# A change to a kernel

A Trainium2 kernel in raw Bass. Each change is traced through the code before it is run; then its result is given, and at the end why.

## The inputs

The reference program's inputs, by name, type and shape:

~~~text
x: float32 [64, 256, 256]
ctx_768: float32 [64, 77, 192]
L0_xattn_Wq: float32 [256, 512]
L0_xattn_Wk: float32 [192, 512]
L0_xattn_Wv: float32 [192, 512]
L0_xattn_Wo: float32 [512, 256]
L0_xattn_bo: float32 [256]
L0_ffn_sim_matrix: float32 [256, 16]
L0_ffn_gates: float32 [16]
L0_ffn_q_proj: float32 [16, 256, 64]
L0_ffn_k_proj: float32 [16, 256, 64]
L0_ffn_v_proj: float32 [16, 256, 64]
L0_ffn_o_proj: float32 [16, 64, 256]
~~~

## The kernel

This version passes the check below. Parts that the changes do not touch are left out, as marked.

~~~python
import concourse.bass as bass
from concourse import mybir
from concourse.alu_op_type import AluOpType as ALU
from contextlib import ExitStack
F32 = mybir.dt.float32
F32R = mybir.dt.float32r
U32 = mybir.dt.uint32
ACT = mybir.ActivationFunctionType
AX = mybir.AxisListType
def xattn_moe_kernel(nc, x, ctx_in, Wq, Wk, Wv, Wo, bo, sim_matrix, gates, q_proj, k_proj, v_proj, o_proj, out, rw_dram):
    B, T, C = x.shape
    NC, DC = ctx_in.shape[1:]
    P = 128
    NT = T // P
    CC = C // P
    INNER = Wq.shape[1]
    D = 64
    H = INNER // D
    HC = INNER // P
    GB = 3
    GROUPS = (B + GB - 1) // GB
    KEYS = GB * NC
    KP = KEYS + KEYS % 2
    TK = KP // 2
    HN = H * NC
    PC = (HN + P - 1) // P
    REST = HN - (PC - 1) * P
# ... lines 28 to 36 left out
    A_ORDER = ("E0", "S0", "S1", "S2", "S3", "E1", "E2", "PT0", "PT1", "PT2", "E3", "M1", "XT", "M2", "M3", "Y", "L1", "L2")
    A_BANKS = 3
    JOBS = ({"E0": ("k", 3), "E1": ("g", 5), "E2": ("v", 0), "E3": ("g", 6), "M1": ("g", 7), "M2": ("v", 1), "L1": ("u", 0),
             "L2": ("u", 1)},
            {"E0": ("v", 2), "E1": ("u", 2), "E2": ("u", 3), "E3": ("u", 4), "M1": ("u", 5), "M2": ("v", 3), "M3": ("ct", 0),
             "L1": ("u", 6), "L2": ("u", 7)},
            {"E0": ("k", 0), "E1": ("k", 1), "E2": ("g", 0), "E3": ("g", 1), "M1": ("g", 2), "M2": ("k", 2), "L1": ("g", 3),
             "L2": ("g", 4)})
# ... lines 45 to 52 stand in the diff
    C_QK, C_S, C_PT, C_PV = 0, 1, 2, 3
    assert B_FILLS % B_BANKS == 0
# ... lines 55 to 64 left out
    def at(per_batch, n, which):
        return per_batch * n + which + 1
    def on(n):
        return 0 <= n < B
    def job(i, slot):
        if slot not in JOBS[i % 3] or i < -1:
            return None
# ... lines 72 to 79 stand in the diff
                if b * NC < k1 and (b + 1) * NC > k0]
    def first_rows(f):
        pieces = []
        for b, j0, j1, row in u_rows(f):
# ... lines 84 to 88 left out
    FIRST_Dblock = 6
    first_stores = [1] * H + [len(first_rows(f)) + sum(b > 0 for b, *rest in u_rows(f)) for f in range(H)]
    def first_stored(before):
        return [16 * sum(first_stores[s] for s in range(before) if s % FIRST_Dblock == k) for k in range(FIRST_Dblock)]
    es = ExitStack()
    with es:
# ... lines 95 to 98 left out
        def sem(name):
            return es.enter_context(nc.semaphore(name))
# ... lines 101 to 119 left out
        x2_tiles = [x2_first, *[late_tiles[:, k * NT * C:(k + 1) * NT * C].rearrange("p (t c) -> p t c", t=NT) for k in range(2)]]
# ... lines 121 to 128 left out
        ct = sb("ct", [TK, 2, 2 * P])
        xT = split("xT", [P, CC, T])
# ... lines 131 to 133 left out
        draft = sb("draft", [P, 2, 4 * C], F32R)
# ... lines 135 to 139 left out
        pT = [w_[:, :].rearrange("p (a b) -> p a b", a=PC) for w_ in (pT_hi, pT_lo)]
# ... lines 141 to 170 left out
        p2T = [mixs[1][:, 2 * k:2 * k + 2, :].rearrange("p a b -> p (a b)")[:, 0:3 * P].rearrange("p (a b) -> p a b", a=3)
# ... lines 172 to 177 stand in the diff
        def bank_a(slot):
            return banks_a[A_ORDER.index(slot) % A_BANKS]
        def first_bank(kind, f):
            return banks_a[OPENING.index((kind, f)) % A_BANKS]
        def bank_job(gm, kind, f):
            if kind == "ct":
# ... lines 184 to 196 stand in the diff
            return banks_c[{C_QK: 1, C_S: 0, C_PT: 1, C_PV: 0}[fill]]
        bank_rT, bank_y2 = banks_c[0], banks_c[1]
        xt_fill, xt_hi, xt_evac = sem("xt_fill"), sem("xt_hi"), sem("xt_evac")
        s_fill = sem("s_fill")
        pt_fill, pt_hi, pt_evac = sem("pt_fill"), sem("pt_hi"), sem("pt_evac")
        y_fill, y_evac = sem("y_fill"), sem("y_evac")
        ct_fill, ct_hi, ct_evac = sem("ct_fill"), sem("ct_hi"), sem("ct_evac")
        kv_fill, kv_hi, kv_evac = sem("kv_fill"), sem("kv_hi"), sem("kv_evac")
# ... lines 205 to 211 stand in the diff
        rT_fill, y2_fill, y2_evac = sem("rT_fill"), sem("y2_fill"), sem("y2_evac")
        c_fill, c_hi, c_evac = sem("c_fill"), sem("c_hi"), sem("c_evac")
        x_in, ct_in, y_out = sem("x_in"), sem("ct_in"), sem("y_out")
        ln_stats = [sem(f"ln_stats{k}") for k in (1, 2)]
        ln_var = [sem(f"ln_var{k}") for k in (1, 2)]
        ln_pow = [sem(f"ln_pow{k}") for k in (1, 2)]
        ln_done = [sem(f"ln_done{k}") for k in (1, 2)]
        rn_step = sem("rn_step")
        xb_ready = sem("xb_ready")
        s_max_ready, p_exp, p_sum_ready, p_ready = sem("s_max_ready"), sem("p_exp"), sem("p_sum_ready"), sem("p_ready")
        top_ready, idx_ready = sem("top_ready"), sem("idx_ready")
        pool_step = sem("pool_step")
        g_ready, e_ready, w_ready, w_sum_ready = sem("g_ready"), sem("e_ready"), sem("w_ready"), sem("w_sum_ready")
        rw_ready, qkv_ready, v2_ready = sem("rw_ready"), sem("qkv_ready"), sem("v2_ready")
# ... lines 226 to 228 left out
        consts, wt_in, wt_hi, wt_ready = sem("consts"), [sem(f"wt_in{k}") for k in range(3)], sem("wt_hi"), sem("wt_ready")
# ... lines 230 to 284 left out
                            wo2_rows[:, k * EP // 2:(k + 1) * EP // 2, :], EP // 2) for k in range(2)],
# ... lines 286 to 292 stand in the diff
        block = es.enter_context(nc.Block())
        @block.sync
        def _(sp):
            def load_x(n):
                if n:
                    sp.wait_ge(xb_ready, at(1, n - 1, 0))
                    sp.wait_ge(ln_done[0], at(NT, n - 1, NT - 1))
                sp.dma_start(xt[:, :, :], x[n, :, :].rearrange("(t p) c -> p t c", p=P)).then_inc(x_in, 16)
            def load_ctx(gm):
                if gm:
                    sp.wait_ge(ct_fill, at(1, gm - 1, 0))
                rows = ctx_in[GB * gm:min(GB * gm + GB, B), :, :].rearrange("b k d -> (b k) d")
                for k in range(2):
                    keys = slice(k * TK, min((k + 1) * TK, rows.shape[0]))
                    count = keys.stop - keys.start
                    if count > 0:
                        sp.dma_start(ct[0:count, k, 0:DC], rows[keys, :]).then_inc(ct_in, 16)
# ... lines 310 to 322 stand in the diff
                        sp.dma_start(uo[p0:p0 + count, chunk, :, :].rearrange("p l c -> p (l c)").bitcast(F32),
                                     src[row:row + count, e * 2 * C:(e + 1) * 2 * C].bitcast(F32)).then_inc(out_sem, 16)
                for b, k0, k1, row in u_rows(f):
                    if gm or b:
                        sp.dma_start(u_dram[gm, b, :, :].rearrange("(h k) x -> k h x", h=H)[k0:k1, 2 * hc:2 * hc + 2, :],
                                     src[row:row + k1 - k0, :].bitcast(F32).rearrange("p (h x) -> p h x", h=2)
                                     ).then_inc(out_sem, 16)
# ... lines 330 to 337 stand in the diff
                sp.wait_ge(s_fill, at(2 * NT, n - 1, 3))
                sp.dma_start(gq[:, :, :, :, :].rearrange("p a b c d -> p (a b c d)").bitcast(F32), g_dram[gm, b, :, :]).then_inc(g_in, 16)
# ... lines 340 to 347 stand in the diff
                sp.wait_ge(y_fill, at(1, n - 1, 0))
                full = (PC - 1) * P
                sp.dma_start(uo[:, 0:PC - 1, :, :].rearrange("p a b c -> p a (b c)").bitcast(F32),
# ... lines 351 to 353 left out
            def store(n):
                sp.wait_ge(y2_evac, at(1, n, 0))
                sp.dma_start(out[n, :, :].rearrange("(t p) c -> p t c", p=P), y[:, :, :]).then_inc(y_out, 16)
            load_ctx(0)
            def load_weights(pieces):
                for k in pieces:
                    if k >= SLOTS:
                        sp.wait_ge(wt_ready, max(p for p in range(k) if STAGE[p] == STAGE[k]) + 1)
                    for view, src in PIECES[k][0]:
                        sp.dma_start(view(stage[STAGE[k]]), src).then_inc(wt_in[STAGE[k]], 16)
# ... lines 364 to 370 left out
            sp.dma_start(bo_all[:, :], bo.partition_broadcast(P)).then_inc(small_in, 16)
            def step(i):
                def turn(slot):
                    if job(i, slot):
                        gm, kind, f = job(i, slot)
                        if kind == "g":
                            store_g(gm, f)
                        elif kind == "u":
                            store_u(gm, f)
                def weights(at_step, *pieces):
                    if i == at_step:
                        load_weights(pieces)
                if i % 3 == 2 and i // 3 + 3 < GROUPS:
# ... lines 384 to 419 stand in the diff
        @block.tensor
        def _(pe):
            def product(dst, lhs, rhs, start=True, stop=True):
                nc.tensor.matmul(dst, lhs[1], rhs[0], start=start, stop=False)
                nc.tensor.matmul(dst, lhs[0], rhs[1], start=False, stop=False)
                return nc.tensor.matmul(dst, lhs[0], rhs[0], start=False, stop=stop)
            def part(pair, *at_):
                return [t[at_] for t in pair]
            def freed(slot, i):
                for back in range(A_BANKS, 3 * len(A_ORDER), A_BANKS):
                    place = A_ORDER.index(slot) - back
                    held, at_step = A_ORDER[place % len(A_ORDER)], i + place // len(A_ORDER)
                    if held[:2] == "PT":
# ... lines 433 to 458 stand in the diff
                if kind == "ct":
# ... lines 460 to 476 left out
            def weights(n, piece):
                if n == 0:
                    pe.wait_ge(wt_ready, piece + 1)
            def a_xT(n):
                pe.wait_ge(ln_done[0], at(NT, n, NT - 1))
                for cc in range(CC):
                    for t in range(NT):
                        last = nc.tensor.transpose(bank_xt(n)[:, cc * T + t * P:cc * T + (t + 1) * P],
                                                   xn[:, t, cc * P:(cc + 1) * P], ident[:, :])
                last.then_inc(xt_fill, 1)
# ... lines 487 to 492 left out
                        last = nc.tensor.transpose(bank_job(gm, "ct", 0)[:, k * KP + tile * TK:k * KP + tile * TK + count],
                                                   ct[0:count, tile, k * P:(k + 1) * P], ident[0:count, 0:count])
# ... lines 495 to 510 left out
            def j_g(gm, f):
                hc, cc = f // 2, f % 2
# ... lines 513 to 520 left out
            def j_u(gm, f):
                hc, tile = f // 2, f % 2
# ... lines 523 to 530 left out
            def a_s(n, j):
                half, t = j // 2, j % 2
                if j == 0:
                    pe.wait_ge(xt_evac, at(1, n, 0))
                    if n:
                        pe.wait_ge(g_in, 16 * n)
                    else:
                        pe.wait_ge(g_evac, at(H, 0, H - 1))
                for cc in range(CC):
                    last = product(bank_s(n, j)[:, 0:HB * NC].rearrange("p (a b) -> p a b", a=2),
                                   part(xT, slice(None), cc, slice(t * P, (t + 1) * P)),
                                   [gq[:, 2 * half:2 * half + 2, cc, k, :] for k in range(2)], cc == 0, cc == CC - 1)
                last.then_inc(s_fill, 1)
            def a_pT(n, k):
                if k == 0:
                    pe.wait_ge(p_ready, at(2, n, 1))
                for t, chunk in ([(0, c) for c in range(PC - 1)], [(t, PC - 1) for t in range(NT)], [(1, c) for c in range(PC - 1)])[k]:
                    rows, col = (REST, t) if chunk == PC - 1 else (P, chunk)
                    last = nc.tensor.transpose(bank_pt(n, k)[0:rows, col * P:(col + 1) * P],
                                               probs[:, t, chunk * P:chunk * P + rows], ident[:, :])
                last.then_inc(pt_fill, 1)
            def a_y(n, t):
                if t == 0:
# ... lines 554 to 567 stand in the diff
                    last.then_inc(y_fill, 1)
# ... lines 569 to 653 left out
            for k, (kind, f) in enumerate(OPENING):
# ... lines 655 to 667 left out
                    j_g(0, f)
# ... lines 669 to 684 stand in the diff
                def fill(slot, n, fn, *k):
                    if on(n):
                        freed(slot, i)
                        fn(n, *k)
                def turn(slot):
# ... lines 690 to 703 left out
                turn("E0")
# ... lines 705 to 735 stand in the diff
                do(now, b_qkv, 1)
                turn("M3")
                do(now, b_qkv, 2)
# ... lines 739 to 751 left out
        def _(act):
            copy = ACT.Copy
            def split_weights(k):
                hi = PIECES[k][1]
                act.wait_ge(wt_in[STAGE[k]], 16 * loads_before(k))
                nc.scalar.activation(hi, stage[STAGE[k]][:, 0:hi.shape[1]], copy).then_inc(wt_hi, 1)
# ... lines 758 to 762 left out
            def a_xT(n):
                act.wait_ge(xt_fill, at(1, n, 0))
                nc.scalar.activation(xT[0][:, :, :].rearrange("p a b -> p (a b)"), bank_xt(n)[:, :], copy).then_inc(xt_hi, 1)
# ... lines 766 to 779 left out
            def j_k(gm, hc):
                act.wait_ge(kv_fill, at(H, gm, hc))
                if hc >= 2:
                    act.wait_ge(g_fill, at(H, gm, 2 * hc - 3))
                elif gm == 0:
                    act.wait_ge(pad_done, 4)
                else:
                    act.wait_ge(u_fill, at(H, gm - 1, 2 * hc + 5))
                stacks(bank_job(gm, "k", hc), hc % 2, keys)
            def j_v(gm, hc):
                act.wait_ge(kv_fill, at(H, gm, HC + hc))
                if hc < 2:
                    act.wait_ge(g_fill, at(H, gm, 2 * hc + 5))
# ... lines 793 to 810 stand in the diff
                if f >= FIRST_Dblock:
                    act.wait_ge(first_out[slot], first_stored(f)[slot])
                src = bank_job(0, "g", f)[:, 0:2 * KP].rearrange("p (h x) -> p h x", h=2)
                nc.scalar.activation(gq[:, f // 2, f % 2, 0, :].rearrange("p (h k) -> p h k", h=2), src[:, :, 0:NC], copy)
# ... lines 815 to 825 stand in the diff
                    dst = first_dblock[slot][0:TK, :]
                dst = dst.rearrange("p (h l c) -> p l h c", h=2, l=2)
                nc.scalar.activation(dst[:, 0], bank_job(gm, "u", f)[0:TK, :].rearrange("p (h c) -> p h c", h=2), copy).then_inc(u_hi, 1)
            def a_exp(n, j):
                half, t = j // 2, j % 2
                act.wait_ge(s_max_ready, at(2 * NT, n, j))
                for k in range(HB):
                    h = half * HB + k
                    last = nc.scalar.activation(probs[:, t, h * NC:(h + 1) * NC], bank_s(n, j)[:, k * NC:(k + 1) * NC], ACT.Exp,
                                                bias=s_max[:, j, k:k + 1], accum_out=p_sum[:, half, 0, t, k:k + 1])
                last.then_inc(p_exp, 1)
            def a_pT(n, k):
# ... lines 838 to 867 left out
            def ln1_b(n):
                if n:
                    act.wait_ge(xt_fill, at(1, n - 1, 0))
                    act.wait_ge(pt_fill, at(3, n - 1, 2))
                ln_b(0, n, xt, xn)
# ... lines 873 to 878 stand in the diff
            def c_part(n, fill, dst, src):
# ... lines 880 to 893 left out
                                         accum_out=p2_sum[:, 0, t:t + 1]).then_inc(p2_exp, 1)
# ... lines 895 to 900 stand in the diff
                if n:
# ... lines 902 to 905 left out
            def c_rw(n):
# ... lines 907 to 919 left out
            for kind, f in OPENING:
# ... lines 921 to 930 left out
                    j_g(0, f)
# ... lines 932 to 949 stand in the diff
                def turn(slot):
                    if job(i, slot):
                        gm, kind, f = job(i, slot)
# ... lines 953 to 960 left out
                        else:
# ... lines 962 to 1000 stand in the diff
                do(now, b_first, 0)
                do(before, c_pT)
                do(now, b_first, 1)
                turn("L1")
                do(before, c_pv)
                do(before, c_mix, 0)
# ... lines 1007 to 1019 stand in the diff
        def _(dve):
# ... lines 1021 to 1029 left out
            def split_weights(k):
                dve.wait_ge(wt_hi, k + 1 if k < CC else k + 1 - CC)
                for lo, hi, rows, cols in PIECES[k][2]:
                    last = V.tensor_tensor(lo, stage[STAGE[k]][rows, cols], hi.bitcast(F32), ALU.subtract)
                last.then_inc(wt_ready, 1)
# ... lines 1035 to 1058 left out
            def ln1_a(n):
                dve.wait_ge(x_in, 16 * (n + 1))
                ln_a(0, n, xt)
# ... lines 1062 to 1076 left out
            def a_xT(n):
                hi, lo = flat(xT, slice(None), slice(None), slice(None))
                dve.wait_ge(xt_hi, at(1, n, 0))
                V.tensor_tensor(lo, bank_xt(n)[:, :], hi.bitcast(F32), ALU.subtract).then_inc(xt_evac, 1)
# ... lines 1081 to 1095 left out
            def j_v(gm, hc):
                dve.wait_ge(kv_hi, at(H, gm, HC + hc))
                stacks(bank_job(gm, "v", hc), hc % 2, keys)
            def first_g(f):
# ... lines 1100 to 1103 left out
                V.tensor_tensor(dst[:, 1, :, 1:GB], src[:, :, NC:KEYS].rearrange("p h (b k) -> p h b k", b=GB - 1),
                                dst[:, 0, :, 1:GB].bitcast(F32), ALU.subtract).then_inc(g_evac, 1)
            def j_g(gm, f):
                dve.wait_ge(g_hi, at(H, gm, f))
                if gm == 0:
# ... lines 1109 to 1121 stand in the diff
                dve.wait_ge(s_fill, at(2 * NT, n, j))
                V.tensor_reduce(s_max[:, j, :], bank_s(n, j)[:, 0:HB * NC].rearrange("p (a b) -> p a b", a=HB), AX.X, ALU.max,
                                negate=True).then_inc(s_max_ready, 1)
            def a_psum(n, half):
                dve.wait_ge(p_exp, at(2 * NT, n, 2 * half + 1))
                if n:
                    dve.wait_ge(p_ready, at(2, n - 1, half))
                V.reciprocal(p_sum[:, half, 1, :, :], p_sum[:, half, 0, :, :]).then_inc(p_sum_ready, 1)
            def a_pT(n, k):
# ... lines 1131 to 1134 left out
                else:
                    cols = slice(k // 2 * P, (k // 2 + 1) * P)
                    V.tensor_tensor(pT[1][:, 0:PC - 1, cols], bank_pt(n, k)[:, :].rearrange("p (a b) -> p a b", a=PC - 1),
                                    pT[0][:, 0:PC - 1, cols].bitcast(F32), ALU.subtract).then_inc(pt_evac, 1)
# ... lines 1139 to 1145 stand in the diff
                V.tensor_tensor(x2T[1][:, :, t * P:(t + 1) * P], bank_b(B_XT + t)[:, 0:CC * P].rearrange("p (a b) -> p a b", a=CC),
                                x2T[0].bitcast(F32)[:, :, t * P:(t + 1) * P], ALU.subtract).then_inc(b_evac, 1)
# ... lines 1148 to 1213 left out
            def c_y(n):
                dve.wait_ge(y2_fill, at(1, n, 0))
# ... lines 1216 to 1222 stand in the diff
                def turn(slot):
                    if job(i, slot):
                        gm, kind, f = job(i, slot)
# ... lines 1226 to 1233 left out
                        else:
# ... lines 1235 to 1291 stand in the diff
                do(before, c_pT)
                do(now, b_qkv, 2)
                do(now, b_qkv, 3)
                do(before, c_mix, 0)
                do(before, c_mix, 1)
                turn("L1")
                do(now, b_qkv, 4)
# ... lines 1299 to 1311 stand in the diff
            def sim_sums():
# ... lines 1313 to 1330 left out
            for kind, f in OPENING:
# ... lines 1332 to 1349 left out
                    j_g(0, f)
# ... lines 1351 to 1365 stand in the diff
                step(i)
        @block.gpsimd
        def _(pool):
# ... lines 1369 to 1384 left out
            def power(n, k):
                pool.wait_ge(ln_var[k], at(k + 2, n, k + 1))
                m = (k + 1) * NT
                src = pow_in[k][:, :, :].rearrange("p a b -> p (a b)")[:, 0:m]
                dst = pow_out[k][:, :, :].rearrange("p a b -> p (a b)")[:, 0:m]
                if n:
                    pool.wait_ge(ln_done[k], at(NT, n - 1, NT - 1))
                    if k == 1:
                        pool.wait_ge(rn_step, at(3, n - 1, 0))
                G.tensor_tensor(dst, src, expo[:, 0:m], ALU.pow).then_inc(ln_pow[k], 1)
                pool.wait_ge(ln_pow[k], at(1, n, 0))
                G.tensor_tensor(shift[k][:, :], minus[k][:, :], pow_out[k][:, 0, :], ALU.mult).then_inc(ln_shift[k], 1)
# ... lines 1397 to 1444 left out
            def c_v(n):
                pool.wait_ge(qkv_ready, at(NT, n, NT - 1))
                if n:
                    pool.wait_ge(y2_fill, at(1, n - 1, 0))
# ... lines 1449 to 1453 left out
            def a_p(n, half):
                pool.wait_ge(p_sum_ready, at(2, n, half))
                part = probs[:, :, half * HB * NC:(half + 1) * HB * NC].rearrange("p t (h k) -> p t h k", h=HB)
# ... lines 1457 to 1476 stand in the diff
                do(now, b_route_1)
                do(now, b_route_2)
                do(now, b_w)
                do(now, b_rw)
                do(nxt, a_xb)
            power(0, 0)
            a_xb(0)
            pool.wait_ge(sim_norm, 2)
# ... lines 1485 to 1490 stand in the diff
        'L0_ffn_gates', 'L0_ffn_q_proj', 'L0_ffn_k_proj', 'L0_ffn_v_proj', 'L0_ffn_o_proj']
# ... lines 1492 to 1509 left out
~~~

## The check

Each version is built for the chip and then run in the instruction-level simulator with its race detector on. The run must end, and the outputs must be finite and agree with the reference within bounds. A version can fail by a data race, a semaphore race, a deadlock, NaN or inf, wrong values, a read of memory that it has not written, or a refusal by the build. The simulator fills memory that was never written with NaN and refuses most reads of bytes that still belong to an earlier tile.

## Change 1, to the kernel above

~~~diff
--- before.py
+++ after.py
@@ -45,8 +45,8 @@
     SLOT = {job: slot for jobs in JOBS for slot, job in jobs.items()}
     OPENING = (("ct", 0), ("k", 0), ("k", 1), ("g", 0), ("g", 1), ("xT", 0), ("k", 2), ("g", 2), ("g", 3), ("k", 3), ("g", 4),
                ("g", 5), ("v", 0), ("g", 6), ("g", 7), ("s", 0), ("s", 1), ("v", 1), ("s", 2), ("s", 3), ("u", 0), ("u", 1),
-               ("v", 2), ("u", 2), ("u", 3), ("pT", 0), ("pT", 1), ("v", 3), ("pT", 2), ("u", 4), ("u", 5), ("u", 6), ("u", 7),
-               ("ct", 1), ("y", 0))
+               ("v", 2), ("u", 2), ("u", 3), ("pT", 0), ("pT", 1), ("v", 3), ("pT", 2), ("u", 4), ("u", 5), ("xT", 1), ("u", 6),
+               ("u", 7), ("ct", 1), ("s", 4), ("s", 5), ("s", 6), ("s", 7))
     assert len(A_ORDER) % A_BANKS == 0
     B_XT, B_QKV = 0, 2
     B_FILLS, B_BANKS = B_QKV + NT * EP, 3
@@ -72,8 +72,23 @@
         kind, f = JOBS[i % 3][slot]
         gm = i // 3 + (2 if kind == "ct" or i % 3 == 2 else 1)
         return (gm, kind, f) if 1 <= gm < GROUPS else None
-    def stored(gm):
-        return 16 * (H // 2 + H) * (gm - 1)
+    DRAFT = {"E1": 0, "E2": 2, "E3": 3, "M1": 1, "L1": 0, "L2": 1}
+    FIRST_USE = (0, 1, 4, 5)
+    def step_of(gm, kind, f):
+        r = [SLOT[kind, f] in jobs and jobs[SLOT[kind, f]] == (kind, f) for jobs in JOBS].index(True)
+        return 3 * (gm - 1) + r if r < 2 else 3 * (gm - 2) + 2
+    def stored(draft_k, i, slot, itself):
+        count = 0
+        for at_step in range(-1, i + 1):
+            for s in A_ORDER:
+                if at_step == i and s == slot and not itself:
+                    return count
+                if DRAFT.get(s) == draft_k and job(at_step, s):
+                    gm, kind, f = job(at_step, s)
+                    count += {"g": 16, "u": 16 * len(u_rows(f))}.get(kind, 0)
+                if at_step == i and s == slot:
+                    return count
+        return count
     def u_rows(f):
         k0, k1 = (0, TK) if f % 2 == 0 else (TK, KEYS)
         return [(b, max(k0 - b * NC, 0), min(k1 - b * NC, NC), max(b * NC - k0, 0)) for b in range(GB)
@@ -172,6 +187,7 @@
                for k in range(2)]
         first_dblock = [draft[:, 0, :], draft[:, 1, :], *[mixs[k][:, j * EP // 2:(j + 1) * EP // 2, :].rearrange("p a b -> p (a b)")
                                                           for k in range(2) for j in range(2)]]
+        dblock = [first_dblock[k] for k in FIRST_USE]
         banks_a = [es.enter_context(nc.psum_tensor(f"bank_a{k}", [P, 512], F32)) for k in range(A_BANKS)]
         banks_b = [es.enter_context(nc.psum_tensor(f"bank_b{k}", [P, 512], F32)) for k in range(B_BANKS)]
         banks_c = [es.enter_context(nc.psum_tensor(f"bank_c{k}", [P, 512], F32)) for k in range(2)]
@@ -184,13 +200,11 @@
                 return first_bank(kind, gm) if gm < 2 else bank_a(SLOT[kind, f])
             return bank_a(SLOT[kind, f]) if gm else first_bank(kind, f)
         def bank_xt(n):
-            return bank_a("XT") if n else first_bank("xT", 0)
+            return bank_a("XT") if n > 1 else first_bank("xT", n)
         def bank_s(n, j):
-            return bank_a(f"S{j}") if n else first_bank("s", j)
+            return bank_a(f"S{j}") if n > 1 else first_bank("s", 2 * NT * n + j)
         def bank_pt(n, k):
             return bank_a(f"PT{k}") if n else first_bank("pT", k)
-        def bank_y(n):
-            return bank_a("Y") if n else first_bank("y", 0)
         def bank_b(fill):
             return banks_b[fill % B_BANKS]
         def bank_c(fill):
@@ -205,7 +219,7 @@
         g_fill, g_hi, g_evac = sem("g_fill"), sem("g_hi"), sem("g_evac")
         u_fill, u_hi, u_evac = sem("u_fill"), sem("u_hi"), sem("u_evac")
         g_in, u_in = sem("g_in"), sem("u_in")
-        draft_out = [sem(f"draft_out{k}") for k in range(2)]
+        draft_out = [sem(f"draft_out{k}") for k in range(4)]
         first_out = [sem(f"first_out{k}") for k in range(FIRST_Dblock)]
         wq_fill, wq_hi = sem("wq_fill"), sem("wq_hi")
         b_fill, b_hi, b_evac = sem("b_fill"), sem("b_hi"), sem("b_evac")
@@ -286,7 +300,7 @@
         ]
         W_K, W_Q, W_V, W_O, W_QKV, W_O2 = 0, 2, 3, 5, (7, 9, 11, 13), 15
         assert len(PIECES) == W_O2 + 1 and all(piece[1] is None or piece[1].shape[1] <= SP_COLS for piece in PIECES)
-        STAGE = (0, 1, 2, 0, 1, 2, 0, 1, 2, 0, 1, 2, 1, 2, 1, 1)
+        STAGE = (0, 1, 2, 0, 1, 2, 0, 1, 2, 0, 1, 2, 1, 1, 1, 1)
         def loads_before(piece):
             return sum(len(PIECES[k][0]) for k in range(piece + 1) if STAGE[k] == STAGE[piece])
         SPLIT_AFTER = {("k", 1): (W_V,), ("k", 2): (W_O - 1, W_O)}
@@ -310,13 +324,14 @@
                         sp.dma_start(ct[0:count, k, DC:2 * P], rows[keys, P:DC]).then_inc(ct_in, 16)
             def store_g(gm, f):
                 sp.wait_ge(g_evac, at(H, gm, f))
-                b0, src, out_sem = (0, draft[:, f % 2, :], draft_out[f % 2]) if gm else (1, first_dblock[f % FIRST_Dblock], first_out[f % FIRST_Dblock])
+                at_k = DRAFT[SLOT["g", f]]
+                b0, src, out_sem = (0, dblock[at_k], draft_out[at_k]) if gm else (1, first_dblock[f % FIRST_Dblock], first_out[f % FIRST_Dblock])
                 sp.dma_start(g_dram[gm, b0:GB, :, f * 4 * NC:(f + 1) * 4 * NC].rearrange("b p x -> p b x"),
                              src[:, b0 * 4 * NC:GB * 4 * NC].bitcast(F32).rearrange("p (b x) -> p b x", x=4 * NC)
                              ).then_inc(out_sem, 16)
             def store_u(gm, f):
-                hc, slot = f // 2, (H + f) % FIRST_Dblock
-                src, out_sem = (draft[:, f % 2, :], draft_out[f % 2]) if gm else (first_dblock[slot], first_out[slot])
+                hc, slot, at_k = f // 2, (H + f) % FIRST_Dblock, DRAFT[SLOT["u", f]]
+                src, out_sem = (dblock[at_k], draft_out[at_k]) if gm else (first_dblock[slot], first_out[slot])
                 sp.wait_ge(u_evac, at(H, gm, f))
                 if gm == 0:
                     for e, row, chunk, p0, count in first_rows(f):
@@ -330,8 +345,9 @@
             def load_g(n):
                 gm, b = n // GB, n % GB
                 if gm:
-                    for k in range(2):
-                        sp.wait_ge(draft_out[k], stored(gm) + 16 * (H // 2))
+                    for k in range(4):
+                        if stored(k, step_of(gm, "g", H - 1), SLOT["g", H - 1], True):
+                            sp.wait_ge(draft_out[k], stored(k, step_of(gm, "g", H - 1), SLOT["g", H - 1], True))
                 else:
                     for k in range(FIRST_Dblock):
                         sp.wait_ge(first_out[k], first_stored(H)[k])
@@ -340,8 +356,8 @@
             def load_u(n):
                 gm, b = n // GB, n % GB
                 if gm:
-                    for k in range(2):
-                        sp.wait_ge(draft_out[k], stored(gm + 1))
+                    for k in range(4):
+                        sp.wait_ge(draft_out[k], stored(k, step_of(gm, "u", H - 1), SLOT["u", H - 1], True))
                 else:
                     for k in range(FIRST_Dblock):
                         sp.wait_ge(first_out[k], first_stored(2 * H)[k])
@@ -384,36 +400,34 @@
                     load_ctx(i // 3 + 3)
                 if i % 3 == 2 and on(i + 1) and i + 1 > 0:
                     load_u(i + 1)
-                turn("E0")
-                weights(1, 15)
-                if on(i + 2) and i + 2 > 0:
+                if on(i + 2) and i + 2 > 1:
                     load_g(i + 2)
-                weights(-1, 9)
-                weights(0, 12)
+                weights(0, 11)
                 turn("E1")
-                weights(0, 13)
+                weights(1, 14)
                 if on(i - 2):
                     store(i - 2)
                 turn("E2")
+                weights(0, 12)
                 turn("E3")
-                weights(-1, 10)
+                weights(1, 15)
                 turn("M1")
-                weights(-1, 11)
-                weights(0, 14)
-                turn("M2")
+                weights(-1, 9)
                 if i % 3 != 1 and on(i + 2):
                     load_u(i + 2)
                 if on(i + 3):
                     load_x(i + 3)
+                weights(-1, 10)
                 turn("L1")
                 turn("L2")
+                weights(0, 13)
             for f in range(H):
                 store_g(0, f)
             load_x(1)
+            load_g(1)
             for f in range(H):
                 store_u(0, f)
-                if f == 3:
-                    load_weights(range(6, 9))
+            load_weights(range(6, 9))
             for i in range(-1, B + 2):
                 step(i)
             sp.wait_ge(y_out, 16 * B)
@@ -433,26 +447,24 @@
                         if on(at_step + 1) and at_step >= 0:
                             return pe.wait_ge(pt_evac, at(3, at_step + 1, int(held[2])))
                     elif held == "Y":
-                        if on(at_step + 1) and at_step >= 0:
+                        if on(at_step + 1):
                             return pe.wait_ge(y_evac, at(1, at_step + 1, 0))
                     elif held == "XT":
-                        if on(at_step + 2) and at_step >= -1:
+                        if on(at_step + 2) and at_step >= 0:
                             return pe.wait_ge(xt_evac, at(1, at_step + 2, 0))
                     elif held[0] == "S":
-                        if on(at_step + 1) and at_step >= 0:
+                        if on(at_step + 1) and at_step >= 1:
                             return pe.wait_ge(p_exp, at(2 * NT, at_step + 1, int(held[1])))
                     elif job(at_step, held):
                         return taken(*job(at_step, held))
                 return first_taken(*[held for held in OPENING if first_bank(*held) is bank_a(slot)][-1])
             def first_taken(kind, f):
                 if kind == "xT":
-                    pe.wait_ge(xt_evac, at(1, 0, 0))
+                    pe.wait_ge(xt_evac, at(1, f, 0))
                 elif kind == "s":
-                    pe.wait_ge(p_exp, at(2 * NT, 0, f))
+                    pe.wait_ge(p_exp, at(2 * NT, f // (2 * NT), f % (2 * NT)))
                 elif kind == "pT":
                     pe.wait_ge(pt_evac, at(3, 0, f))
-                elif kind == "y":
-                    pe.wait_ge(y_evac, at(1, 0, 0))
                 else:
                     taken(f if kind == "ct" else 0, kind, f)
             def taken(gm, kind, f):
@@ -554,14 +566,14 @@
                     if n:
                         pe.wait_ge(u_in, 32 * n)
                     else:
-                        for k in range(FIRST_Dblock):
-                            pe.wait_ge(first_out[k], first_stored(2 * H)[k])
+                        for s in range(H, 2 * H, 2):
+                            pe.wait_ge(first_out[s % FIRST_Dblock], first_stored(s + 1)[s % FIRST_Dblock])
                     pe.wait_ge(pt_evac, at(3, n, 1))
                 else:
                     pe.wait_ge(pt_evac, at(3, n, 2))
                 for chunk in range(PC):
                     rows = slice(0, REST if chunk == PC - 1 else P)
-                    last = product(bank_y(n)[:, t * C:(t + 1) * C],
+                    last = product(bank_a("Y")[:, t * C:(t + 1) * C],
                                    [w_[rows, chunk, t * P:(t + 1) * P] for w_ in pT],
                                    [uo[rows, chunk, k, :] for k in range(2)], chunk == 0, chunk == PC - 1)
                 if t == NT - 1:
@@ -669,16 +681,14 @@
                 elif kind == "u":
                     j_u(0, f)
                 elif kind == "xT":
-                    a_xT(0)
+                    a_xT(f)
                 elif kind == "s":
-                    a_s(0, f)
-                elif kind == "pT":
+                    a_s(f // (2 * NT), f % (2 * NT))
+                else:
                     a_pT(0, f)
-                else:
-                    a_y(0, 0)
-                    a_y(0, 1)
             def step(i):
-                nxt, ahead, now, before, earlier = i + 2, i + 1 or -1, i, i - 1, i - 2
+                nxt, ahead, now, before, earlier = i + 2, i + 1, i, i - 1, i - 2
+                normed, rows, probs_of = [n if n >= start else -1 for n, start in ((nxt, 2), (ahead, 2), (ahead, 1))]
                 def do(n, fn, *k):
                     if on(n):
                         fn(n, *k)
@@ -705,31 +715,31 @@
                 do(before, c_rT)
                 do(before, b_qkv, 7)
                 do(earlier, c_y, 0)
-                fill("S0", ahead, a_s, 0)
+                fill("S0", rows, a_s, 0)
                 do(before, b_qkv, 8)
-                fill("S1", ahead, a_s, 1)
+                fill("S1", rows, a_s, 1)
                 do(earlier, c_y, 1)
                 do(before, b_qkv, 9)
-                fill("S2", ahead, a_s, 2)
+                fill("S2", rows, a_s, 2)
                 do(before, b_qkv, 10)
-                fill("S3", ahead, a_s, 3)
+                fill("S3", rows, a_s, 3)
                 do(earlier, c_y, 2)
                 do(before, b_qkv, 11)
                 turn("E1")
                 do(earlier, c_y, 3)
                 turn("E2")
                 do(before, b_qkv, 12)
-                fill("PT0", ahead, a_pT, 0)
-                fill("PT1", ahead, a_pT, 1)
+                fill("PT0", probs_of, a_pT, 0)
+                fill("PT1", probs_of, a_pT, 1)
                 do(before, b_qkv, 13)
-                fill("PT2", ahead, a_pT, 2)
+                fill("PT2", probs_of, a_pT, 2)
                 do(before, b_qkv, 14)
                 turn("E3")
                 do(before, b_qkv, 15)
                 do(now, b_xT, 0)
                 do(now, b_xT, 1)
                 turn("M1")
-                fill("XT", nxt, a_xT)
+                fill("XT", normed, a_xT)
                 turn("M2")
                 do(before, c_qk)
                 do(now, b_qkv, 0)
@@ -793,18 +803,24 @@
                 else:
                     act.wait_ge(u_fill, at(H, gm, 2 * hc - 3))
                 stacks(bank_job(gm, "v", hc), hc % 2, keys)
+            def draft_free(gm, kind, f):
+                i, slot = step_of(gm, kind, f), SLOT[kind, f]
+                at_k = DRAFT[slot]
+                if stored(at_k, i, slot, False):
+                    act.wait_ge(draft_out[at_k], stored(at_k, i, slot, False))
+                else:
+                    act.wait_ge(first_out[FIRST_USE[at_k]], first_stored(2 * H)[FIRST_USE[at_k]])
+                if at_k >= 2 and on(i - 2):
+                    act.wait_ge(y2_fill, at(1, i - 2, 0))
+                return dblock[at_k]
             def j_g(gm, f):
-                slot = f % 2
                 act.wait_ge(g_fill, at(H, gm, f))
                 if gm == 0:
                     first_g(f)
                     return
-                if gm == 1 and f < 2:
-                    act.wait_ge(first_out[slot], first_stored(2 * H)[slot])
-                if gm > 1 or f >= 2:
-                    act.wait_ge(draft_out[slot], stored(gm) + 16 * (f // 2))
+                to = draft_free(gm, "g", f)
                 src = bank_job(gm, "g", f)[:, 0:2 * KP].rearrange("p (h x) -> p h x", h=2)[:, :, 0:KEYS]
-                dst = draft[:, slot, 0:GB * 4 * NC].rearrange("p (b l h k) -> p l h b k", b=GB, l=2, h=2)
+                dst = to[:, 0:GB * 4 * NC].rearrange("p (b l h k) -> p l h b k", b=GB, l=2, h=2)
                 nc.scalar.activation(dst[:, 0], src.rearrange("p h (b k) -> p h b k", b=GB), copy).then_inc(g_hi, 1)
             def first_g(f):
                 slot = f % FIRST_Dblock
@@ -815,11 +831,9 @@
                 dst = first_dblock[slot][:, 0:GB * 4 * NC].rearrange("p (b l h k) -> p l h b k", b=GB, l=2, h=2)
                 nc.scalar.activation(dst[:, 0, :, 1:GB], src[:, :, NC:KEYS].rearrange("p h (b k) -> p h b k", b=GB - 1), copy).then_inc(g_hi, 1)
             def j_u(gm, f):
-                slot = f % 2
                 act.wait_ge(u_fill, at(H, gm, f))
                 if gm:
-                    act.wait_ge(draft_out[slot], stored(gm) + 16 * (H // 2) + 32 * (f // 2))
-                    dst = draft[0:TK, slot, :]
+                    dst = draft_free(gm, "u", f)[0:TK, :]
                 else:
                     slot = (H + f) % FIRST_Dblock
                     act.wait_ge(first_out[slot], first_stored(H + f)[slot])
@@ -873,6 +887,8 @@
             def ln2_b(n):
                 if n:
                     act.wait_ge(b_fill, b_at(n - 1, B_XT + 1))
+                else:
+                    act.wait_ge(wt_ready, 9 + 1)
                 if n > 1:
                     act.wait_ge(mix_lo, at(4, n - 2, 1))
                 ln_b(1, n, x2_tiles[n % 3], x2n)
@@ -895,6 +911,7 @@
             def c_pT(n):
                 if n:
                     act.wait_ge(y2_fill, at(1, n - 1, 0))
+                act.wait_ge(draft_out[2], stored(2, n + 1, "E2", True))
                 c_part(n, C_PT, p2T[0][:, :, :].rearrange("p a b -> p (a b)"), bank_c(C_PT)[:, 0:3 * P])
             def c_rT(n):
                 act.wait_ge(rT_fill, at(1, n, 0))
@@ -932,18 +949,21 @@
                 elif kind == "u":
                     j_u(0, f)
                 elif kind == "xT":
-                    a_xT(0)
+                    a_xT(f)
                 elif kind == "s":
-                    a_exp(0, f)
+                    a_exp(f // (2 * NT), f % (2 * NT))
                 elif kind == "pT":
                     a_pT(0, f)
+                    if f == 2:
+                        ln1_b(1)
                 for k in SPLIT_AFTER.get((kind, f), ()):
                     split_weights(k)
                 if (kind, f) == ("k", 3):
                     act.wait_ge(small_in, 48)
                     nc.scalar.activation(half_e[:, :], sig[:, :], ACT.Exp, scale=-1.0).then_inc(sig_step, 1)
             def step(i):
-                nxt, ahead, now, before, earlier = i + 2, i + 1 or -1, i, i - 1, i - 2
+                nxt, ahead, now, before, earlier = i + 2, i + 1, i, i - 1, i - 2
+                normed, rows, probs_of = [n if n >= start else -1 for n, start in ((nxt, 2), (ahead, 2), (ahead, 1))]
                 def do(n, fn, *k):
                     if on(n):
                         fn(n, *k)
@@ -962,39 +982,41 @@
                             j_u(gm, f)
                 turn("E0")
                 do(before, c_rT)
-                do(ahead, a_exp, 0)
-                do(ahead, a_exp, 1)
-                do(ahead, a_exp, 2)
-                do(ahead, a_exp, 3)
-                if i == -1:
-                    split_weights(6)
+                do(rows, a_exp, 0)
+                do(rows, a_exp, 1)
+                do(rows, a_exp, 2)
+                do(rows, a_exp, 3)
+                if i == 0:
+                    split_weights(9)
+                do(now, ln2_b)
+                turn("E1")
+                if i == 0:
+                    split_weights(10)
+                if i == 1:
+                    split_weights(14)
+                turn("E2")
+                do(probs_of, a_pT, 0)
+                do(probs_of, a_pT, 1)
+                do(before, c_rw)
+                do(probs_of, a_pT, 2)
                 if i == 0:
                     split_weights(11)
-                do(now, ln2_b)
-                turn("E1")
+                do(normed, ln1_b)
+                turn("E3")
                 if i == 1:
                     split_weights(15)
-                turn("E2")
-                do(ahead, a_pT, 0)
-                do(ahead, a_pT, 1)
-                do(before, c_rw)
-                do(ahead, a_pT, 2)
-                if i == -1:
-                    split_weights(7)
-                if i == 0:
-                    split_weights(12)
-                do(nxt, ln1_b)
-                turn("E3")
                 do(now, b_xT, 0)
                 do(now, b_xT, 1)
                 turn("M1")
                 if i == -1:
-                    split_weights(8)
+                    split_weights(6)
                 if i == 0:
-                    split_weights(13)
-                do(nxt, a_xT)
+                    split_weights(12)
+                do(normed, a_xT)
                 do(before, c_qk)
                 turn("M2")
+                if i == -1:
+                    split_weights(7)
                 do(before, c_exp)
                 do(now, b_exp)
                 turn("M3")
@@ -1007,13 +1029,11 @@
                 do(before, c_mix, 1)
                 do(before, c_mix, 2)
                 do(before, c_mix, 3)
-                if i == -1:
-                    split_weights(9)
                 if i == 0:
-                    split_weights(14)
+                    split_weights(13)
                 turn("L2")
                 if i == -1:
-                    split_weights(10)
+                    split_weights(8)
             for i in range(-1, B + 2):
                 step(i)
         @block.vector
@@ -1109,13 +1129,12 @@
                     first_g(f)
                     return
                 src = bank_job(gm, "g", f)[:, 0:2 * KP].rearrange("p (h x) -> p h x", h=2)[:, :, 0:KEYS]
-                dst = draft[:, f % 2, 0:GB * 4 * NC].rearrange("p (b l h k) -> p l h b k", b=GB, l=2, h=2)
+                dst = dblock[DRAFT[SLOT["g", f]]][:, 0:GB * 4 * NC].rearrange("p (b l h k) -> p l h b k", b=GB, l=2, h=2)
                 V.tensor_tensor(dst[:, 1], src.rearrange("p h (b k) -> p h b k", b=GB), dst[:, 0].bitcast(F32),
                                 ALU.subtract).then_inc(g_evac, 1)
             def j_u(gm, f):
-                slot = f % 2
                 dve.wait_ge(u_hi, at(H, gm, f))
-                dst = (draft[0:TK, slot, :] if gm else first_dblock[(H + f) % FIRST_Dblock][0:TK, :]).rearrange("p (h l c) -> p l h c", h=2, l=2)
+                dst = (dblock[DRAFT[SLOT["u", f]]] if gm else first_dblock[(H + f) % FIRST_Dblock])[0:TK, :].rearrange("p (h l c) -> p l h c", h=2, l=2)
                 V.tensor_tensor(dst[:, 1], bank_job(gm, "u", f)[0:TK, :].rearrange("p (h c) -> p h c", h=2), dst[:, 0].bitcast(F32),
                                 ALU.subtract).then_inc(u_evac, 1)
             def a_s(n, j):
@@ -1139,7 +1158,7 @@
             def a_y(n):
                 dve.wait_ge(y_fill, at(1, n, 0))
                 dve.wait_ge(xb_ready, at(1, n, 0))
-                V.tensor_tensor(x2_tiles[n % 3][:, :, :].rearrange("p a b -> p (a b)"), bank_y(n)[:, :],
+                V.tensor_tensor(x2_tiles[n % 3][:, :, :].rearrange("p a b -> p (a b)"), bank_a("Y")[:, :],
                                 xb[:, :, :].rearrange("p a b -> p (a b)"), ALU.add).then_inc(y_evac, 1)
             def b_xT(n, t):
                 dve.wait_ge(b_hi, at(NT, n, t))
@@ -1216,7 +1235,8 @@
                 V.tensor_tensor(y[:, :, :].rearrange("p a b -> p (a b)"), bank_y2[:, :],
                                 x2_tiles[n % 3][:, :, :].rearrange("p a b -> p (a b)"), ALU.add).then_inc(y2_evac, 1)
             def step(i):
-                nxt, ahead, now, before, earlier = i + 2, i + 1 or -1, i, i - 1, i - 2
+                nxt, ahead, now, before, earlier = i + 2, i + 1, i, i - 1, i - 2
+                normed, rows, probs_of = [n if n >= start else -1 for n, start in ((nxt, 2), (ahead, 2), (ahead, 1))]
                 def do(n, fn, *k):
                     if on(n):
                         fn(n, *k)
@@ -1235,57 +1255,59 @@
                             j_u(gm, f)
                 do(before, b_qkv, 6)
                 turn("E0")
+                if i == 0:
+                    split_weights(9)
                 do(before, b_qkv, 7)
-                do(ahead, a_s, 0)
+                do(rows, a_s, 0)
                 do(now, ln2_a)
                 do(before, b_qkv, 8)
-                do(ahead, a_s, 1)
+                do(rows, a_s, 1)
                 do(before, b_qkv, 9)
-                do(ahead, a_s, 2)
+                do(rows, a_s, 2)
                 do(before, b_qkv, 10)
-                do(ahead, a_psum, 0)
-                do(ahead, a_s, 3)
+                do(rows, a_psum, 0)
+                do(rows, a_s, 3)
                 do(now, b_norm, 0)
-                do(nxt, ln1_a)
+                do(normed, ln1_a)
                 do(now, b_norm, 1)
-                do(ahead, a_psum, 1)
+                do(rows, a_psum, 1)
                 do(now, b_norm, 2)
-                if i == -1:
-                    split_weights(6)
-                if i == 0:
-                    split_weights(11)
                 do(before, b_qkv, 11)
                 turn("E1")
+                if i == 0:
+                    split_weights(10)
                 if i == 1:
-                    split_weights(15)
+                    split_weights(14)
                 do(earlier, c_y)
                 do(before, b_qkv, 12)
                 turn("E2")
-                do(ahead, a_pT, 0)
-                do(ahead, a_pT, 1)
+                do(probs_of, a_pT, 0)
+                do(probs_of, a_pT, 1)
                 do(before, b_qkv, 13)
-                do(ahead, a_pT, 2)
-                if i == -1:
-                    split_weights(7)
+                do(probs_of, a_pT, 2)
                 if i == 0:
-                    split_weights(12)
+                    split_weights(11)
                 do(before, b_qkv, 14)
                 do(before, b_qkv, 15)
                 turn("E3")
+                if i == 1:
+                    split_weights(15)
                 do(now, b_xT, 0)
                 do(now, b_xT, 1)
                 turn("M1")
                 if i == -1:
-                    split_weights(8)
+                    split_weights(6)
                 if i == 0:
-                    split_weights(13)
-                do(nxt, a_xT)
+                    split_weights(12)
+                do(normed, a_xT)
                 do(now, b_top)
                 do(before, c_qk)
                 do(now, b_index)
                 do(before, c_s)
                 do(before, c_p)
                 turn("M2")
+                if i == -1:
+                    split_weights(7)
                 do(now, b_wsum)
                 do(ahead, a_y)
                 turn("M3")
@@ -1299,13 +1321,11 @@
                 do(before, c_mix, 2)
                 do(before, c_mix, 3)
                 do(now, b_qkv, 5)
-                if i == -1:
-                    split_weights(9)
                 if i == 0:
-                    split_weights(14)
+                    split_weights(13)
                 turn("L2")
                 if i == -1:
-                    split_weights(10)
+                    split_weights(8)
             def sim_squares():
                 dve.wait_ge(small_in, 48)
                 V.tensor_tensor(sim_sq[:, :, :], sim_raw[:, :, :], sim_raw[:, :, :], ALU.mult).then_inc(sim_step, 1)
@@ -1351,15 +1371,17 @@
                 elif kind == "u":
                     j_u(0, f)
                 elif kind == "xT":
-                    a_xT(0)
+                    a_xT(f)
                 elif kind == "s":
-                    a_s(0, f)
-                elif kind == "pT":
+                    a_s(f // (2 * NT), f % (2 * NT))
+                else:
                     a_pT(0, f)
-                else:
-                    a_y(0)
+                    if f == 1:
+                        ln1_a(1)
                 if (kind, f) in (("s", 2), ("u", 0)):
                     a_psum(0, 0 if kind == "s" else 1)
+                if (kind, f) in (("s", 6), ("s", 7)):
+                    a_psum(1, f - 6)
                 for k in SPLIT_AFTER.get((kind, f), ()):
                     split_weights(k)
             for i in range(-1, B + 2):
@@ -1457,20 +1479,23 @@
                 G.tensor_tensor(part, part, p_sum[:, half, 1, :, :].unsqueeze(3).to_broadcast([P, NT, HB, NC]),
                                 ALU.mult).then_inc(p_ready, 1)
             def c_mix(n, j):
+                if j == 2:
+                    pool.wait_ge(draft_out[3], stored(3, n + 1, "E3", True))
                 pool.wait_ge(mix_hi, at(4, n, j))
                 G.tensor_tensor(mixs[1][:, 2 * j:2 * j + 2, :], mix[:, 2 * j:2 * j + 2, :],
                                 mixs[0].bitcast(F32)[:, 2 * j:2 * j + 2, :], ALU.subtract).then_inc(mix_lo, 1)
             def step(i):
-                nxt, ahead, now, before, earlier = i + 2, i + 1 or -1, i, i - 1, i - 2
+                nxt, ahead, now, before, earlier = i + 2, i + 1, i, i - 1, i - 2
+                normed, rows, probs_of = [n if n >= start else -1 for n, start in ((nxt, 2), (ahead, 2), (ahead, 1))]
                 def do(n, fn, *k):
                     if on(n):
                         fn(n, *k)
                 for j in range(4):
                     do(earlier, c_mix, j)
                 do(now, power, 1)
-                do(ahead, a_p, 0)
-                do(ahead, a_p, 1)
-                do(nxt, power, 0)
+                do(rows, a_p, 0)
+                do(rows, a_p, 1)
+                do(normed, power, 0)
                 do(before, b_sum, 0)
                 do(before, b_sum, 1)
                 do(before, c_v)
@@ -1485,6 +1510,9 @@
             G.tensor_tensor(sim_n[:, :], sim_n[:, :], expo[:, NT:NT + 1].to_broadcast([P, E]), ALU.pow).then_inc(sim_norm, 1)
             a_p(0, 0)
             a_p(0, 1)
+            power(1, 0)
+            a_p(1, 0)
+            a_p(1, 1)
             for i in range(-1, B + 2):
                 step(i)
 _INS = ['x', 'ctx_768', 'L0_xattn_Wq', 'L0_xattn_Wk', 'L0_xattn_Wv', 'L0_xattn_Wo', 'L0_xattn_bo', 'L0_ffn_sim_matrix',
~~~

### Trace

1. Diff inventory, in order.
   - OPENING: drops `("y",0)`; adds xT 1 and s 4..7.
   - Helpers: `DRAFT`, `FIRST_USE`, `step_of`, and `stored` per draft. `dblock` has four blocks; 2 and 3 are first_dblock[4] and [5], inside mixs[1]. `draft_out` grows to 4.
   - Bank functions for xT, s and Y change.
   - `STAGE[13]` goes from 2 to 1.
   - SP: store sources, load_g/load_u waits and weight-load places change; load_g(1) moves into the opening.
   - PE: the conditions of `freed` and `first_taken` change, a_y's first_out waits shrink, and guards `rows`, `probs_of` and `normed` appear.
   - ACT: `draft_free`, a wt_ready wait in ln2_b(0), a draft_out[2] wait in c_pT, and moved splits.
   - DVE: moved splits, batch 1 pieces in the opening.
   - Pool: draft_out[3] wait in c_mix, batch 1 power and a_p in the opening.

2. OPENING and banks. The list has 39 entries. s5, s6 and s7 sit at 36, 37 and 38, so they are the last holders of banks 0, 1 and 2. At step -1, E0 (bank 0) finds Y at step -2 off and S/PT/XT off, and falls to s5: p_exp >= 6. E1 (bank 2) falls to s7: p_exp >= 8. E3 (bank 1) falls to s6. Y (bank 0) finds E2's g0 through `taken`. The conditions S `>= 1`, PT `>= 0`, XT `>= 0` match rows >= 2, probs_of >= 1, normed >= 2. The banks are covered.

3. `step_of` and `stored`. Step -1 gives gm = -1//3 + 2 = 1, and step_of(1,"g",0) = 3*(1-2)+2 = -1, which agrees. Draft 0 holds g3 at step -1 L1, g5 at step 0 E1, then u0 at step 0 L1. load_g(3) waits stored(0, 0, "M1", True) = 32. Can u0's increments meet that 32 instead? ACT's `draft_free` for u0 itself waits draft_out[0] >= 32 before writing, and the store follows u_evac, so the order is fixed.

4. New aliasing with mixs[1]. E2 at step i writes the bytes of p2T and of c_mix 0 and 1. `if at_k >= 2 and on(i - 2): act.wait_ge(y2_fill, at(1, i - 2, 0))` puts it after the last reader. PE issues c_y(i-2, 3) ahead of E2, so no cycle arises. In the other direction, c_pT waits draft_out[2] through E2, and c_mix j = 2 waits draft_out[3] through E3. First use waits first_out 0, 1, 4 or 5 at its full total.

5. a_y(0) now waits only s = 8, 10, 12, 14. Are direct uo rows missing? Direct stores belong to b = 0. If its keys lie below TK, only even f writes them; each slot total includes its even job. `first_rows` is partly left out. For the mixs[0] slots, load_u(1) waits every first_out total, and u_in >= 32 gates a_y(1), ahead of ln2_b(1) and of c_mix(0). That path orders them.

6. Opening additions. SP's load_g(1) waits s_fill >= 4, and PE reaches s3 at index 19, before any u. DVE's ln1_a(1) needs x_in 32, issued after the g stores. ACT's ln1_b(1) waits pt_fill 3, already met at pT 2. a_psum(1,0) after s 6 waits p_exp 6, and a_psum(1,1) after s 7 waits p_exp 8; both exps come from a_s results already produced. Nothing here blocks.

7. Weight loads, piece by piece, against the splits.
   - 6..8: loaded in the opening; split after M1, M2 and L2 of step -1.
   - 9: loaded after M1 of step -1 (wt_ready >= 7); split at step 0 after E0 on DVE. ln2_b(0) waits wt_ready >= 10, after ACT's own split 9.
   - 10: loaded before L1 of step -1 (wt_ready >= 8); split after E1 of step 0.
   - 11: loaded before E1 of step 0 (wt_ready >= 9); split before E3.
   - 12: loaded after E2 of step 0 (wt_ready >= 11); split after M1.
   - 13: loaded on SP at `turn("L1")`, `turn("L2")`, `weights(0, 13)`, hence behind the L2 store of step 0. Its splits on ACT and DVE stand before `turn("L2")`.

8. Does step 0 have an L2 store? JOBS[0]["L2"] is ("u", 1), and gm = 0//3 + 1 = 1. That is a job whenever GROUPS > 1; the opening's ("ct", 1) and the group 1 jobs of step -1 are built for that. SP's turn calls store_u(1, 1), which executes `sp.wait_ge(u_evac, at(H, gm, f))` = 8 + 1 + 1 = 10.

9. Who brings u_evac to 10? Only DVE's j_u(1,1), in its step 0 `turn("L2")`. Ahead of it DVE runs split_weights(13), which waits wt_hi >= 13 + 1 - 2 = 12. The twelfth increment is ACT's split_weights(13), also before ACT's `turn("L2")`. It waits `wt_in[STAGE[13]]` = wt_in[1] >= 16 * loads_before(13), a total that includes piece 13's own DMA. SP issues that DMA only after its wait for u_evac 10. The chain closes: SP on DVE, DVE on ACT, ACT on SP.

10. Could an earlier load satisfy wt_in[1]? `loads_before` counts all loads for stage 1 through piece 13. The later pieces 14 and 15 are issued at step 1, behind the same stuck SP queue. Could another queue issue piece 13? The printed SP step holds its only `weights(0, 13)`; the opening loads printed are range(6, 9), and a load of 13 there would need wt_ready >= 13. The former code loaded 14, split at this same place, after M1 and ahead of L1 and L2, so it had no such cycle.

11. Remaining places. Piece 14 is loaded after E1 of step 1 and split after E1; piece 15 likewise around E3. Those orders agree on all three queues. Piece 13 moved to stage 1 waits wt_ready >= 13 (piece 12), which is met. The aliases of stages 0 and 2 are left out.

12. Weighing. The cycle of steps 8 and 9 is certain on every schedule, since each side is program order plus an exact semaphore total, and it is met in step 0. No race was found before it. The forecast is a hang near the end of step 0, with SP at u_evac >= 10, ACT at wt_in[1] and DVE at wt_hi >= 12.

Verdict before the run: it deadlocks (chance of passing: 3 in 100).

### Result

The version deadlocked.

~~~text
DeadlockException: Deadlock detected!
simulate(): machine quiescent with 20 timeline(s) still parked — deadlock:
  Core 0: DVE waits for ACT, ACT waits for SP, SP waits for DVE.
  Core 0: DVE is stuck at I-32302 (TensorTensor, kernel.py:1053): wt_hi (Sem185) is 11 and must be >= 12. ACT I-24427 (Activation, kernel.py:767) would add 1, but ACT is stuck at it; 2 more instructions would add to it.
  Core 0: ACT is stuck at I-244
~~~

## Trying a fix

Trace steps 8 and 9 found this cycle: DVE's `wt_hi` 11 of 12 is its split of piece 13, whose ACT half is missing. The printed ACT and SP lines give the rest, since the message is cut. Piece 13's load must precede SP's L2 wait; the old piece 14 place supplies that.

~~~diff
--- before.py
+++ after.py
@@ -414,4 +414,5 @@
                 turn("M1")
                 weights(-1, 9)
+                weights(0, 13)
                 if i % 3 != 1 and on(i + 2):
                     load_u(i + 2)
@@ -421,5 +422,4 @@
                 turn("L1")
                 turn("L2")
-                weights(0, 13)
             for f in range(H):
                 store_g(0, f)
~~~

After M1 of step 0, SP waits `wt_ready` >= 13, which DVE's split of piece 12 supplies right after its own M1, so no later SP work is needed. Stage 1 is then free and both splits of 13 can run before L2. The order 12, 13, 14, 15 on `wt_in[1]` stays. The main risk is a fault of the new draft aliases or the later piece 15 that the hang hid, since several aliases are left out. Chance of passing: 72 in 100.

The patched version passed the check.

The pass confirms the order of loads and splits in the simulator; the patched version was not run on a chip. The patch cures the cycle and keeps the rest of the change. SP's wait for `wt_ready` >= 13 now stands ahead of `load_u(2)` and `load_x(3)` in step 0, so those can no longer be issued before it. By the printed order, just before `turn("L1")` or between the two turns would also serve.

## Why change 1 failed

The rule is that an in-order queue must not wait for work that needs a later entry of the same queue. It follows from the code. Before the change, piece 14 was split at this place and loaded after M1, ahead of both stores. The Trainium skill's page "Debugging Trainium Hangs" lists unsatisfiable semaphore waits as a cause of hangs, so a chip would hang too (not run).

The trace in hindsight. The forecast was right, and steps 8 and 9 decided it. The pass of the patched version supports the closings of steps 2 to 6 in the simulator only. Step 5 leaned on `first_rows`, which is partly left out, and step 11 left the aliases of stages 0 and 2 open. The check found no second fault behind the hang.

To carry over. When a staged load or its consumer is moved between slots, place the load, each engine's use of it and the neighbouring stores in one order. Check that the loading queue does not first wait for work that its consumers issue only after using the load.
